# A change to a kernel

A Trainium2 kernel in Tile for eight cores. Each change is traced through the code before it is run; then its result is given, and at the end why.

## The reference

~~~python
import numpy as np
import jax
import jax.numpy as jnp
def _softmax(x, axis=-1):
    return jax.nn.softmax(x, axis=axis)
def _gelu(x):
    return jax.nn.gelu(x, approximate=True)
def _silu(x):
    return jax.nn.silu(x)
def _sigmoid(x):
    return jax.nn.sigmoid(x)
def _layernorm(x, axis=-1, eps=1e-05):
    m = jnp.mean(x, axis=axis, keepdims=True)
    v = jnp.var(x, axis=axis, keepdims=True)
    return (x - m) / jnp.sqrt(v + eps)
def _scatter_add(tgt, idx, src, axis=0):
    return tgt.at[idx].add(src)
def _segment_sum(src, seg, n):
    return jax.ops.segment_sum(src, seg, n)
kernel_name = 'mk_xattn_seq_d1_seqx_r4_088bf2'
def setup_float32(seed: int=0):
    np.random.seed(seed)
    _w = jnp.asarray
    def _rec_inputs():
        import jax
        import jax.numpy as jnp
        _rk = jax.random.key(0)
        x = -0.000719 + 1.001 * jax.random.normal(jax.random.fold_in(_rk, 1), (8, 112, 320), jnp.float32)
        _lenS = 112 - jax.random.randint(jax.random.fold_in(_rk, 7), (8,), 0, max(1, 112 // 4) + 1, jnp.int32)
        _lenS2 = 375 - jax.random.randint(jax.random.fold_in(_rk, 8), (8,), 0, max(1, 375 // 4) + 1, jnp.int32)
        _ctx_2048P = jax.random.normal(jax.random.fold_in(_rk, 11), (8, 16, 512), jnp.float32)
        _ctx_2048c = jax.random.dirichlet(jax.random.fold_in(_rk, 511), 0.3 * jnp.ones((16,), jnp.float32), (8, 375))
        _ctx_2048t = jnp.einsum('bsk,bkd->bsd', _ctx_2048c, _ctx_2048P)
        _ctx_2048t = _ctx_2048t * jax.lax.rsqrt(jnp.mean(jnp.square(_ctx_2048t)) + 1e-12) * 0.953939
        ctx_2048 = 0.00257118 + 0.99863 * (_ctx_2048t + 0.3 * jax.random.normal(jax.random.fold_in(_rk, 611), (8, 375, 512), jnp.float32))
        fside_S_0 = jax.random.uniform(jax.random.fold_in(_rk, 12), (112,), jnp.float32, 0.0, 0.999706)
        return (x, ctx_2048, fside_S_0)
    x, ctx_2048, fside_S_0 = _rec_inputs()
    def _L0_xattn_setup():
        import jax, jax.numpy as jnp
        import numpy as np
        HEADS = 20
        NUM_TOKENS = 4
        IP_SCALE = 1.0
        SEM_SCALE = 0.5
        RESCALE = 1.0
        EPS = 1e-12
        def _l2norm(x, axis=-1):
            n = jnp.sqrt(jnp.sum(x * x, axis=axis, keepdims=True))
            return x / jnp.maximum(n, EPS)
        key = jax.random.key(0)
        ks = jax.random.split(key, 10)
        B, S, C = (2, 256, 320)
        T, E = (81, 512)
        inp = {'hidden_states': jax.random.normal(ks[0], (B, S, C), jnp.float32), 'encoder_hidden_states': jax.random.normal(ks[1], (B, T, E), jnp.float32), 'spatial_mask': jax.random.uniform(ks[2], (S,), jnp.float32), 'W_q': jax.random.normal(ks[3], (C, C), jnp.float32) * C ** (-0.5), 'W_k': jax.random.normal(ks[4], (E, C), jnp.float32) * E ** (-0.5), 'W_v': jax.random.normal(ks[5], (E, C), jnp.float32) * E ** (-0.5), 'W_k_ip': jax.random.normal(ks[6], (E, C), jnp.float32) * E ** (-0.5), 'W_v_ip': jax.random.normal(ks[7], (E, C), jnp.float32) * E ** (-0.5), 'W_out': jax.random.normal(ks[8], (C, C), jnp.float32) * C ** (-0.5), 'b_out': jnp.zeros((C,), jnp.float32)}
        return inp
    _L0_xattn_all = _L0_xattn_setup()
    _L0_xattn_in = {k: v for k, v in _L0_xattn_all.items() if k in ('W_q', 'W_k', 'W_v', 'W_k_ip', 'W_v_ip', 'W_out', 'b_out')}
    del _L0_xattn_all
    return {'x': x, 'ctx_2048': ctx_2048, 'fside_S_0': fside_S_0, 'L0_xattn_W_q': _L0_xattn_in['W_q'], 'L0_xattn_W_k': _L0_xattn_in['W_k'], 'L0_xattn_W_v': _L0_xattn_in['W_v'], 'L0_xattn_W_k_ip': _L0_xattn_in['W_k_ip'], 'L0_xattn_W_v_ip': _L0_xattn_in['W_v_ip'], 'L0_xattn_W_out': _L0_xattn_in['W_out'], 'L0_xattn_b_out': _L0_xattn_in['b_out']}
def reference_float32(x, ctx_2048, fside_S_0, L0_xattn_W_q, L0_xattn_W_k, L0_xattn_W_v, L0_xattn_W_k_ip, L0_xattn_W_v_ip, L0_xattn_W_out, L0_xattn_b_out):
    import jax
    import jax.numpy as jnp
    def _L0_xattn_ref(hidden_states, encoder_hidden_states, spatial_mask, W_q, W_k, W_v, W_k_ip, W_v_ip, W_out, b_out):
        import jax, jax.numpy as jnp
        import numpy as np
        HEADS = 20
        NUM_TOKENS = 4
        IP_SCALE = 1.0
        SEM_SCALE = 0.5
        RESCALE = 1.0
        EPS = 1e-12
        def _l2norm(x, axis=-1):
            n = jnp.sqrt(jnp.sum(x * x, axis=axis, keepdims=True))
            return x / jnp.maximum(n, EPS)
        B, S, C = hidden_states.shape
        H = HEADS
        Dh = C // H
        attn_scale = Dh ** (-0.5)
        residual = hidden_states
        text_ehs = encoder_hidden_states[:, :-NUM_TOKENS]
        ip_ehs = encoder_hidden_states[:, -NUM_TOKENS:]
        def heads(x):
            return x.reshape(B, -1, H, Dh).transpose(0, 2, 1, 3)
        q = heads(hidden_states @ W_q)
        k_t = heads(text_ehs @ W_k)
        v_t = heads(text_ehs @ W_v)
        scores_t = jnp.einsum('bhsd,bhtd->bhst', q, k_t) * attn_scale
        probs_t = jax.nn.softmax(scores_t, axis=-1)
        text_out = jnp.einsum('bhst,bhtd->bhsd', probs_t, v_t)
        text_out = text_out.transpose(0, 2, 1, 3).reshape(B, S, C)
        k_ip = heads(ip_ehs @ W_k_ip)
        v_ip = heads(ip_ehs @ W_v_ip)
        attn_scores = jnp.einsum('bhsd,bhnd->bhsn', q, k_ip) * attn_scale
        qsem = jnp.einsum('bhst,bte->bhse', probs_t, text_ehs)
        qsem = _l2norm(qsem)
        ip_n = _l2norm(ip_ehs)
        sem = jnp.einsum('bhse,bne->bhsn', qsem, ip_n)
        sem = jax.lax.stop_gradient(sem)
        fused = attn_scores + SEM_SCALE * sem
        probs_ip = jax.nn.softmax(fused, axis=-1)
        probs_ip = probs_ip * spatial_mask[None, None, :, None]
        ip_out = jnp.einsum('bhsn,bhnd->bhsd', probs_ip, v_ip)
        ip_out = ip_out.transpose(0, 2, 1, 3).reshape(B, S, C)
        out = text_out + IP_SCALE * ip_out
        out = out @ W_out + b_out
        out = out + residual
        return out / RESCALE
    x = _L0_xattn_ref(x, ctx_2048, fside_S_0, L0_xattn_W_q, L0_xattn_W_k, L0_xattn_W_v, L0_xattn_W_k_ip, L0_xattn_W_v_ip, L0_xattn_W_out, L0_xattn_b_out)
    return x
_drawn_inputs = setup_float32
def setup_float32(seed=0):
    import zlib
    import numpy as np
    out = dict(_drawn_inputs(seed))
    spreads = {'L0_xattn_b_out': (0.0, 0.1)}
    factors = {}
    for name, (base, spread) in spreads.items():
        noise = np.random.default_rng([zlib.crc32(name.encode()), seed]).standard_normal(out[name].shape)
        drawn = base * np.exp(spread * noise) if base else spread * noise
        out[name] = jnp.asarray(drawn.astype(out[name].dtype))
    for name, factor in factors.items():
        out[name] = (out[name] * factor).astype(out[name].dtype)
    return out
def setup_inputs():
    return {k: jnp.asarray(v).astype(jnp.bfloat16) for k, v in setup_float32(0).items()}
def reference(**inputs):
    out = reference_float32(**{k: v.astype(jnp.float32) for k, v in inputs.items()})
    return jax.tree.map(lambda v: v.astype(jnp.bfloat16), out)
~~~

## The kernel

This version passes the check below.

~~~python
import numpy as np
import ml_dtypes
from concourse import mybir
from concourse.libnrt import PhysicalAddress, get_dma_mask_from_physical, logical_to_physical_core_id
BF = mybir.dt.bfloat16
F32 = mybir.dt.float32
ACT = mybir.ActivationFunctionType
ALU = mybir.AluOpType
AX = mybir.AxisListType
ET = mybir.EngineType
S, C, T, E = 112, 320, 375, 512
H, DH, NT = 20, 16, 4
TX = T - NT
TP = 384
TCH = [(0, 128), (128, 128), (256, 115)]
TROW = [128, 128, 119]
COFF = [0, 128, 192]
CORES = ("core_a", "core_b", "hbm")
BANK = 2048
W4 = 4 * S
QP = W4 + 16
OP = 8 * S + 16
SLOT = lambda h: h - 16 if h >= 16 else h + 4
VCH = [(4, 8), (12, 8), (0, 4)]
G1H = 12
BROW = 96
LO, HI = 1e-15, 1e15
AW = DH + 2 * NT + 1
SEM, DEN, EIP = DH, DH + NT, DH + NT + 1
NF = 13
GC = NF * H
GOOD = int(np.float32(GC * S).view(np.int32))
def input_shard_spec():
    return {"x": (CORES, None, None), "ctx_2048": (CORES, None, None)}
def _consts():
    m = np.zeros((128, 10), np.float32)
    p = np.arange(128)
    m[:, 0] = 0.25 * ((p // 16) % 2 == 0)
    m[:, 1] = 0.25 * ((p // 16) % 2 == 1)
    m[p, 2 + p // 16] = 1.0
    return m
def _ip_rows():
    v = np.zeros((NT, H, AW), np.float32)
    for m in range(NT):
        v[m, :, EIP + m] = 1.0
    return v.reshape(NT, H * AW)
def kernel(tc, ins, outs):
    nc = tc.nc
    x, ctx, fs = ins["x"], ins["ctx_2048"], ins["fside_S_0"]
    wq, wk, wv = ins["L0_xattn_W_q"], ins["L0_xattn_W_k"], ins["L0_xattn_W_v"]
    wki, wvi, wo, bo = (ins["L0_xattn_W_k_ip"], ins["L0_xattn_W_v_ip"],
                        ins["L0_xattn_W_out"], ins["L0_xattn_b_out"])
    out = outs[0]
    cst_d = nc.inline_tensor(_consts().astype(ml_dtypes.bfloat16), name="cst")
    ipr_d = nc.inline_tensor(_ip_rows().astype(ml_dtypes.bfloat16), name="ip_rows")
    V, A, P, M = nc.vector, nc.scalar, nc.gpsimd, nc.tensor
    with tc.sbuf_pool(name="sb", bufs=1) as sb, tc.psum_pool(name="ps", bufs=1) as ps:
        def st(shape, dt, name):
            return sb.tile(shape, dt, name=name)
        cnt = [0]
        def pt(bank, shape, dt=F32):
            cnt[0] += 1
            return ps.tile(shape, dt, name=f"ps{cnt[0]}", tag=f"ps{cnt[0]}", offset=bank * BANK)
        cst = st([128, 10], BF, "cst_s")
        hm = st([128, 2], F32, "hm")
        ident = st([128, 128], BF, "ident")
        cx = st([128, 3, E], BF, "cx")
        xs = st([S, C], BF, "xs")
        wqs = st([128, 3, TP], BF, "wqs")
        wos = st([128, 3, C], BF, "wos")
        wks = st([128, 4, C], BF, "wks")
        wvs = st([128, 4, C], BF, "wvs")
        wkis = st([128, 4, C], BF, "wkis")
        wvis = st([128, 4, TP], BF, "wvis")
        fss = st([S, 1], BF, "fss")
        warm = st([128, 512], BF, "warm")
        tiny = st([128, 1], F32, "tiny")
        textT = st([128, 4, TP], BF, "textT")
        xT = st([128, 3, S], BF, "xT")
        qB = st([128, 2, 3, S], BF, "qB")
        kT = st([128, 3, TP], BF, "kT")
        G = st([128, 3, T], BF, "G")
        VA = st([128, 3, H, AW], BF, "VA")
        ones = st([128, 128], BF, "ones")
        eall = st([128, 3, 3, OP], BF, "eall")
        pall = st([128, 5, 3, QP], BF, "pall")
        vB = st([128, 3, 128], BF, "vB")
        ipn = st([128, NT], F32, "ipn")
        ipr = st([128, NT], F32, "ipr")
        ipp = st([128, 3, NT], F32, "ipp")
        gw = [st([128, T - i * 128], BF, f"gw{i}") for i in range(2)]
        gm = [st([S, NF * G1H], BF, f"gm{g}") for g in range(2)]
        bad = st([1, 1], F32, "bad")
        cnts = st([1, NF * G1H], F32, "cnts")
        en = [st([S, TX], BF, f"en{i}") for i in range(2)]
        mx = st([S, H], F32, "mx")
        sc = st([S, T], F32, "sc")
        ipsq = st([128, 4, NT], BF, "ipsq")
        cm = st([128, H], F32, "cm")
        ipa = st([S, H, NT], F32, "ipa")
        vw = st([128, C], BF, "vw")
        txt = st([S, H, DH], BF, "txt")
        pip = st([S, 128], BF, "pip")
        fsf = st([S, 1], F32, "fsf")
        txtT = st([128, 3, S], BF, "txtT")
        pipT = st([128, S], BF, "pipT")
        mine = st([S, C], BF, "mine")
        safe = st([S, C], BF, "safe")
        r4 = lambda w: w[:, :].rearrange("(c p) f -> p c f", p=128)
        for i, q in ((0, nc.sync), (1, nc.scalar), (2, nc.sync)):
            n = TROW[i]
            q.dma_start(out=cx[0:n, i, :], in_=ctx[0, i * 128:i * 128 + n, :])
        nc.scalar.dma_start(out=wks[:], in_=r4(wk))
        nc.sync.dma_start(out=xs[:], in_=x[0])
        nc.sync.dma_start(out=cst[:], in_=cst_d[:, :])
        nc.sync.dma_start(out=wqs[:, 0:2, 0:C], in_=wq[0:256, :].rearrange("(c p) f -> p c f", p=128))
        nc.sync.dma_start(out=wqs[64:128, 2, 0:C], in_=wq[256:320, :])
        nc.sync.dma_start(out=wkis[:], in_=r4(wki))
        nc.sync.dma_start(out=wvs[:], in_=r4(wv))
        nc.sync.dma_start(out=wvis[:, :, 0:C], in_=r4(wvi))
        nc.sync.dma_start(out=wos[:, 0:2, :], in_=wo[0:256, :].rearrange("(c p) f -> p c f", p=128))
        nc.sync.dma_start(out=wos[0:64, 2, :], in_=wo[256:320, :])
        nc.sync.dma_start(out=fss[:], in_=fs[:].unsqueeze(1))
        nc.sync.dma_start(out=VA[115:119, 2, :, :], in_=ipr_d[:, :].rearrange("p (h d) -> p h d", h=H))
        V.memset(warm[:], 0.0)
        V.memset(tiny[:], 1.0)
        P.memset(ident[:], 1.0)
        P.affine_select(ident[:], ident[:], pattern=[[-1, 128]], compare_op=ALU.is_equal, fill=0.0,
                        base=0, channel_multiplier=1)
        P.memset(textT[:, :, T:TP], 0.0)
        for i in range(2):
            P.memset(gw[i][:, 0:128], 1.0)
            P.memset(gw[i][:, 128:TX - i * 128], 2.0)
            P.memset(gw[i][:, TX - i * 128:], 1.0)
        P.memset(wqs[0:64, 2, :], 0.0)
        P.memset(wvis[:, :, C:], 0.0)
        P.memset(ones[:], 1.0)
        P.memset(cm[:], -0.5)
        P.tensor_copy(hm[:], cst[:, 0:2])
        P.tensor_copy(wqs[:, :, C:], wqs[:, :, 256:C])
        for i, n in ((slice(0, 2), 128), (2, TCH[2][1])):
            P.memset(VA[0:n, i, :, DEN:DEN + 1], 1.0)
            P.memset(VA[0:n, i, :, EIP:], 0.0)
        P.memset(eall[:, 0:2, :, 8 * S:], 0.0)
        P.memset(eall[:, 2, :, W4:W4 + 16], 0.0)
        P.memset(vB[:], 0.0)
        P.memset(pall[:, :, :, W4:], 0.0)
        P.memset(wos[64:128, 2, :], 0.0)
        P.memset(gm[1][:], 0.0)
        P.memset(pip[:], 0.0)
        P.memset(vw[:], 0.0)
        P.memset(pip[:, BROW:BROW + 1], 1.0)
        nc.sync.dma_start(out=vw[BROW:BROW + 1, :], in_=bo[:].unsqueeze(0))
        with tc.manual_schedule(engines={ET.PE, ET.Activation, ET.DVE, ET.Pool}):
            A.preload_act_table_set("natural_log_exp_and_others")
            A.activation(tiny[:], tiny[:], ACT.Exp)
            wp = pt(7, [128, 512])
            for w in (512, 512, 512, 512, 256):
                M.matmul(wp[:, 0:w], lhsT=warm[:, 0:128], rhs=warm[:, 0:w], start=True, stop=True)
            for i in range(3):
                n = TROW[i]
                if i == 0:
                    halves = [(pt(0, [128, 4, 128], BF), 0, 4, V.tensor_copy)]
                else:
                    halves = [(pt(2 * i - 1, [128, 2, 128], BF), 0, 2, V.tensor_copy),
                              (pt(2 * i, [128, 2, 128], BF), 2, 2, A.copy)]
                for p, c0, nc_, ev in halves:
                    for c in range(c0, c0 + nc_):
                        M.transpose(p[:, c - c0, 0:n], cx[0:n, i, c * 128:(c + 1) * 128], ident[0:n, 0:n])
                    ev(textT[:, c0:c0 + nc_, i * 128:i * 128 + n], p[:, :, 0:n])
            def cols(w, c, j):
                return w[:, c, 128 * j:128 * j + 128]
            def kt(j, b):
                p = pt(b, [128, TX])
                for c in range(4):
                    M.matmul(p[:], lhsT=cols(wks, c, j), rhs=textT[:, c, 0:TX], start=c == 0, stop=c == 3)
                V.tensor_copy(kT[:, j, 0:TX], p[:])
            def kt2(ba, bb):
                pa, pb = pt(ba, [128, 128]), pt(bb, [128, TX - 128])
                for p, lo, t0, t1 in ((pa, 0, 0, 128), (pb, 64, 128, TX)):
                    for c in range(4):
                        M.matmul(p[lo:lo + 64, :], lhsT=wks[:, c, 256:C], rhs=textT[:, c, t0:t1], start=c == 0, stop=c == 3)
                A.copy(kT[0:64, 2, 0:128], pa[0:64, :])
                V.tensor_copy(kT[64:128, 2, 128:TX], pb[64:128, :])
            def gram(i, b, p=None, spans=None, end=True):
                o, n = TCH[i]
                p = p or pt(b, [128, T - o])
                for t0, t1 in spans or ((o, T),):
                    for c in range(4):
                        M.matmul(p[0:n, t0 - o:t1 - o], lhsT=textT[:, c, o:o + n], rhs=textT[:, c, t0:t1],
                                 start=c == 0, stop=c == 3)
                if not end:
                    return p
                if i < 2:
                    V.tensor_tensor(G[0:n, i, o:], p[0:n, :], gw[i][0:n, :], ALU.mult)
                else:
                    V.tensor_copy(G[0:n, i, o:], p[0:n, :])
            def ipnorm():
                n2p = pt(2, [128, NT])
                for c in range(4):
                    M.matmul(n2p[:], lhsT=ones[:], rhs=ipsq[:, c, :], start=c == 0, stop=c == 3)
                V.tensor_scalar(ipn[:], n2p[:], 1e-24, 4.0, ALU.max, ALU.mult)
                P.tensor_tensor(ipr[:], ipn[:], cm[:, 0:NT], ALU.pow)
            def rnd(*steps):
                p = pt(0, [128, 4, 512])
                for k, (o, i) in enumerate(steps):
                    for r in range(2 if (o, i) == (2, 2) else 0, 4):
                        t = r // 2 if (o, i) == (2, 0) else i
                        n = TROW[t]
                        M.matmul(p[0:n, r, 2 * S * k:2 * S * (k + 1)].rearrange("p (e s) -> p e s", e=2),
                                 lhsT=kT[32 * r:32 * r + 32, o, t * 128:t * 128 + n],
                                 rhs=qB[32 * r:32 * r + 32, :, o, :], start=True, stop=True)
                for k, (o, i) in enumerate(steps):
                    n = TROW[i]
                    v = p[0:n, 2 if (o, i) == (2, 2) else 0:, 2 * S * k:2 * S * (k + 1)]
                    if o < 2:
                        d = eall[0:n, o, i, 0:8 * S].rearrange("p (r f) -> p r f", r=4)
                    elif i == 0:
                        d = eall[0:n, o, 0:2, 0:W4].rearrange("p i (r f) -> p i r f", r=2)
                        v = v.rearrange("p (i r) f -> p i r f", i=2)
                    else:
                        d = eall[0:n, o, i, 0:W4].rearrange("p (r f) -> p r f", r=2)
                    A.activation(d, v, ACT.Exp)
            def vproj(i, b, ev=A.copy):
                o, n = TCH[i]
                p = pt(b, [128, C])
                for c in range(4):
                    M.matmul(p[0:n, :], lhsT=textT[:, c, o:o + n], rhs=wvs[:, c, :], start=c == 0, stop=c == 3)
                ev(VA[0:n, i, :, 0:DH], p[0:n, :].rearrange("p (h d) -> p h d", h=H))
                P.tensor_tensor(VA[0:n, i, :, SEM:SEM + NT], G[0:n, i, TX:].unsqueeze(1).broadcast_to([n, H, NT]),
                                ipr[0:n, :].unsqueeze(1).broadcast_to([n, H, NT]), ALU.mult)
            def eT(q, i, n):
                b = (q % 2) * W4
                return eall[0:n, q // 2, i, b:b + W4]
            turn = [0]
            def y(q, jj):
                oj, nj = TCH[jj]
                p = pt(4 + turn[0] % 3, [128, W4])
                turn[0] += 1
                for i in range(jj + 1):
                    n = TCH[i][1]
                    M.matmul(p[0:nj, :], lhsT=G[0:n, i, oj:oj + nj], rhs=eT(q, i, n), start=i == 0, stop=i == jj)
                V.tensor_tensor(pall[0:nj, q, jj, 0:W4], eT(q, jj, nj), p[0:nj, :], ALU.mult)
            def av(q, a, rows=TROW):
                a0 = SLOT(4 * q) % G1H
                for h in range(4):
                    b = (q % 2) * W4 + h * S
                    for i in range(3):
                        n = rows[i]
                        M.matmul(a[:, a0 + h, :], lhsT=eall[0:n, q // 2, i, b:b + 128], rhs=VA[0:n, i, 4 * q + h, :], start=i == 0, stop=i == 2)
            def psum(q, i):
                n = TCH[i][1]
                P.tensor_tensor(pall[0:n, q, 0, 0:W4], pall[0:n, q, 0, 0:W4], pall[0:n, q, i, 0:W4], ALU.add)
            def nn(q, a, ii=(0,)):
                a0 = SLOT(4 * q) % G1H
                for h in range(4):
                    for i in ii:
                        n = TCH[i][1]
                        M.matmul(a[:, a0 + h:a0 + h + 1], lhsT=pall[0:n, q, i, h * S:h * S + 128], rhs=ones[0:n, 0:1], start=i == ii[0], stop=i == ii[-1])
            def kip(b):
                p = pt(b, [128, 3, NT])
                for j in range(3):
                    for c in range(4):
                        M.matmul(p[:, j, :], lhsT=wkis[:, c, COFF[j]:COFF[j] + 128], rhs=textT[:, c, TX:T], start=c == 0, stop=c == 3)
                V.tensor_copy(kT[:, :, TX:T], p[:])
            def vip():
                p = pt(7, [128, 3, NT])
                for j in range(3):
                    for c in range(4):
                        M.matmul(p[:, j, :], lhsT=cols(wvis, c, j), rhs=textT[:, c, TX:T], start=c == 0, stop=c == 3)
                V.tensor_copy(ipp[:], p[:])
            def vspread():
                for j, (s0, ns) in enumerate(VCH):
                    n = 16 * ns
                    P.tensor_tensor(
                        vB[0:n, j, s0 * NT:(s0 + ns) * NT].rearrange("p (h m) -> p h m", m=NT),
                        ipp[0:n, j, :].unsqueeze(1).broadcast_to([n, ns, NT]),
                        cst[0:n, 2:2 + ns].unsqueeze(2).broadcast_to([n, ns, NT]), ALU.mult)
            def vwmm(b):
                p = pt(b, [128, C])
                for j in range(3):
                    M.matmul(p[:], lhsT=vB[:, j, :], rhs=wos[:, j, :], start=j == 0, stop=j == 2)
                return lambda: A.copy(vw[0:H * NT, :], p[0:H * NT, :])
            class Grp:
                def __init__(self, g, ab, nb, tag=""):
                    self.g, self.h0, self.nh = g, (0, G1H)[g], (G1H, H - G1H)[g]
                    self.a = pt(ab, [128, self.nh, AW])
                    self.n = pt(nb, [128, self.nh])
                    t = lambda name, shape: st(shape, F32, f"{name}{g}{tag}")
                    self.D2, self.L, self.y, self.dn, self.N = (t(k, [S, self.nh]) for k in ("D2", "L", "y", "dn", "N"))
                    self.sm = t("sm", [S, self.nh, NT])
                    self.E = t("E", [S, self.nh, NT + 1])
                def bc(self, v):
                    return v.unsqueeze(2).broadcast_to([S, self.nh, NT])
                def rsq(self):
                    A.activation(self.L[:], self.n[0:S, :], ACT.Ln)
                    A.activation(self.y[:], self.L[:], ACT.Exp, scale=-0.5)
                def ncopy(self):
                    A.copy(self.N[:], self.n[0:S, :])
                def inv(self):
                    V.reciprocal(self.dn[:], self.a[0:S, :, DEN])
                def text(self):
                    V.tensor_tensor(txt[:, self.h0:self.h0 + self.nh, :], self.a[0:S, :, 0:DH],
                                    self.dn[:].unsqueeze(2).broadcast_to([S, self.nh, DH]), ALU.mult)
                def flag(self, k0, k1):
                    return gm[self.g][:, k0 * self.nh:k1 * self.nh]
                def ecopy(self):
                    A.copy(self.E[:], self.a[0:S, :, DEN:])
                def good_n(self, eng, src, k=(0, 1)):
                    for i in k:
                        eng.tensor_scalar(self.flag(i, i + 1), src, (LO, HI)[i], None, (ALU.is_ge, ALU.is_le)[i])
                def good_e(self, eng, src, k=(0, 1)):
                    for i in k:
                        eng.tensor_scalar(self.flag(2 + 5 * i, 7 + 5 * i).rearrange("p (h m) -> p h m", h=self.nh),
                                          src, (LO, HI)[i], None, (ALU.is_ge, ALU.is_le)[i])
                def good_r(self):
                    P.tensor_tensor(self.D2[:], self.N[:], self.dn[:], ALU.mult)
                    P.tensor_tensor(self.D2[:], self.D2[:], self.dn[:], ALU.mult)
                    P.tensor_scalar(self.flag(12, 13), self.D2[:], 1e-24, None, ALU.is_ge)
                def sem(self):
                    V.tensor_tensor(self.sm[:], self.a[0:S, :, SEM:SEM + NT], self.bc(self.y[:]), ALU.mult)
                def add(self):
                    V.tensor_tensor(self.sm[:], self.sm[:], ipa[:, self.h0:self.h0 + self.nh, :], ALU.add)
                def mul(self):
                    V.tensor_tensor(self.sm[:], self.sm[:], self.a[0:S, :, EIP:], ALU.mult)
                def exp(self):
                    A.activation(self.sm[:], self.sm[:], ACT.Exp)
                def tot(self):
                    V.tensor_reduce(self.L[:], self.sm[:], AX.X, ALU.add)
                def itot(self):
                    V.reciprocal(self.L[:], self.L[:])
                def prob(self):
                    V.scalar_tensor_tensor(pip[:, self.h0 * NT:(self.h0 + self.nh) * NT].rearrange("p (h m) -> p h m", m=NT),
                                           self.sm[:], fsf[:, 0:1], self.bc(self.L[:]), ALU.mult, ALU.mult)
                def safe_y(self):
                    V.tensor_tensor(self.L[:], self.n[0:S, :], self.dn[:], ALU.mult)
                    V.tensor_tensor(self.L[:], self.L[:], self.dn[:], ALU.mult)
                    V.tensor_scalar(self.L[:], self.L[:], 1e-24, None, ALU.max)
                    P.tensor_tensor(self.y[:], self.L[:], cm[0:S, 0:self.nh], ALU.pow)
                    V.tensor_tensor(self.y[:], self.y[:], self.dn[:], ALU.mult)
                def safe_max(self):
                    V.tensor_reduce(self.D2[:], self.sm[:], AX.X, ALU.max)
                    V.tensor_tensor(self.sm[:], self.sm[:], self.bc(self.D2[:]), ALU.subtract)
            tf = txt[:].rearrange("p h d -> p (h d)")
            def res(po):
                for k in range(2):
                    f = slice(160 * k, 160 * k + 160)
                    M.matmul(po[k][:], lhsT=ident[0:S, 0:S], rhs=xs[:, f], start=True, stop=False)
            def acc(po, l, r, stop=False):
                for k in range(2):
                    M.matmul(po[k][:], lhsT=l, rhs=r[:, 160 * k:160 * k + 160], start=False, stop=stop)
            def outT(b, src, dst, eng):
                p = pt(b, [128, len(src), S], BF)
                for j, t in enumerate(src):
                    M.transpose(p[:, j, :], t, ident[0:S, 0:S])
                def evac():
                    for j, t in enumerate(dst):
                        eng(t, p[:, j, :])
                return evac
            pg = gram(0, 7, spans=((0, 256),), end=False)
            V.tensor_tensor(ipsq[:], textT[:, :, TX:T], textT[:, :, TX:T], ALU.mult)
            p = pt(5, [128, 3, S], BF)
            for j in range(3):
                M.transpose(p[:, j, :], xs[:, COFF[j]:COFF[j] + 128], ident[0:S, 0:S])
            V.tensor_copy(xT[:], p[:])
            kt2(0, 1)
            gram(2, 6)
            ipnorm()
            q2, q1 = pt(5, [128, S]), pt(4, [128, 2, S])
            for j in (2, 0, 1):
                for k in range(3):
                    M.matmul(q2[:] if j == 2 else q1[:, j, :], lhsT=cols(wqs, k, j), rhs=xT[:, k, :],
                             start=k == 0, stop=k == 2)
            V.tensor_tensor(qB[:, :, 2, :], q2[:].unsqueeze(1).broadcast_to([128, 2, S]),
                            hm[:].unsqueeze(2).broadcast_to([128, 2, S]), ALU.mult)
            for e in range(2):
                A.activation(qB[:, e, 0:2, :], q1[:], ACT.Copy, scale=hm[:, e:e + 1])
            def outT0():
                return outT(6, [tf[:, 64:192]], [txtT[:, 0, :]], A.copy)
            def outT4():
                return outT(7, [tf[:, 0:128]], [txtT[:, 2, :]], A.copy)
            def outT2():
                return outT(7, [tf[:, 192:320]], [txtT[:, 1, :]], A.copy)
            def outT3():
                return outT(4, [pip[:]], [pipT[:]], V.tensor_copy)
            def proj_last(po):
                acc(po, pipT[:], vw[:], stop=True)
            kip(3)
            gram(0, 7, pg, ((256, T),))
            gram(1, 6)
            rnd((2, 0), (2, 2))
            kt(0, 5)
            vproj(0, 6, V.tensor_copy)
            y(4, 0)
            rnd((0, 0), (0, 1))
            kt(1, 7)
            y(4, 1)
            y(4, 2)
            psum(4, 1)
            rnd((0, 2), (1, 0))
            y(0, 0), y(1, 0)
            psum(4, 2)
            y(0, 1)
            vproj(1, 7)
            y(0, 2)
            rnd((1, 1), (1, 2))
            psum(0, 1)
            y(1, 1)
            y(2, 0)
            psum(0, 2)
            vproj(2, 7)
            psum(1, 1)
            y(1, 2)
            y(3, 0)
            vip()
            y(2, 1)
            psum(1, 2)
            y(3, 1)
            psum(2, 1)
            vspread()
            y(2, 2)
            y(3, 2)
            V.tensor_copy(fsf[:], fss[:])
            g1 = Grp(0, 0, 1)
            g2 = Grp(1, 2, 3)
            for q in (4, 0, 1):
                nn(q, g1.n)
            g1.rsq()
            g1.ncopy()
            g1.good_n(P, g1.N[:])
            for q in (4, 0, 1):
                av(q, g1.a)
            g1.sem()
            g1.exp()
            g1.inv()
            g1.good_r()
            nn(2, g2.n, (0, 2))
            nn(3, g2.n, (0, 1, 2))
            av(2, g2.a)
            av(3, g2.a)
            g2.rsq()
            g1.text()
            g1.mul()
            g1.ecopy()
            g1.good_e(P, g1.E[:])
            g2.good_n(V, g2.n[0:S, :], (0,))
            g1.tot()
            g2.good_n(V, g2.n[0:S, :], (1,))
            outT0_c, outT4_c = outT0(), outT4()
            outT0_c(), outT4_c()
            g2.sem()
            g2.exp()
            g2.ncopy()
            vwc = vwmm(5)
            g1.itot()
            g2.inv()
            g2.good_r()
            g1.prob()
            vwc()
            po = [pt(k, [S, 160]) for k in (0, 1)]
            res(po)
            acc(po, txtT[:, 0, :], wos[:, 0, :])
            acc(po, txtT[:, 2, :], wos[:, 2, :])
            fp = pt(3, [128, NF * G1H])
            M.matmul(fp[:], lhsT=ones[0:S, :], rhs=gm[0][:], start=True, stop=False)
            g2.mul()
            g2.text()
            outT2()()
            g2.tot()
            g2.good_e(V, g2.a[0:S, :, DEN:], (0,))
            g2.itot()
            g2.good_e(V, g2.a[0:S, :, DEN:], (1,))
            g2.prob()
            M.matmul(fp[:], lhsT=ones[0:S, :], rhs=gm[1][:], start=False, stop=True)
            A.activation(cnts[:], fp[0:1, :], ACT.Copy, accum_out=bad[:])
            p1 = outT3()
            acc(po, txtT[:, 1, :], wos[:, 1, :])
            p1()
            proj_last(po)
            V.tensor_copy(mine[:, 0:160], po[0][:])
            A.copy(mine[:, 160:320], po[1][:])
            good = nc.values_load(bad[:].bitcast(mybir.dt.int32), engines=(ET.PE, ET.Activation, ET.DVE, ET.Pool))
            with tc.If(good < GOOD):
                k = 0
                for o in range(3):
                    for r in range(2 if o == 2 else 0, 4):
                        for e in range(2):
                            h = 16 + 2 * (r - 2) + e if o == 2 else 8 * o + 2 * r + e
                            x0 = (2 * (r - 2) + e if o == 2 else 2 * r + e) * S
                            k += 1
                            for r_, b, t0, t1 in ((r - 2, 4, 0, 128), (r, 1, 128, T)) if o == 2 else ((r, 1 + k % 2, 0, T),):
                                p = pt(b, [S, t1 - t0])
                                M.matmul(p[:], lhsT=qB[32 * r_:32 * r_ + 32, e, o, :],
                                         rhs=kT[32 * r_:32 * r_ + 32, o, t0:t1], start=True, stop=True)
                                V.tensor_copy(sc[:, t0:t1], p[:])
                            V.tensor_copy(ipa[:, SLOT(h), :], sc[:, TX:])
                            V.tensor_reduce(mx[:, h:h + 1], sc[:, 0:TX], AX.X, ALU.max)
                            V.tensor_scalar(mx[:, h:h + 1], mx[:, h:h + 1], -1.0, None, ALU.mult)
                            A.activation(en[k % 2][:], sc[:, 0:TX], ACT.Exp, bias=mx[:, h:h + 1])
                            pT = pt(3, [128, 3, S], BF)
                            for i in range(3):
                                c, n = TCH[i]
                                M.transpose(pT[0:n, i, :], en[k % 2][:, c:c + n], ident[0:S, 0:S])
                                V.tensor_copy(eall[0:n, o, i, x0:x0 + S], pT[0:n, i, :])
                s1, s2 = Grp(0, 0, 1, "s"), Grp(1, 2, 3, "s")
                for q in range(5):
                    g = s2 if q in (2, 3) else s1
                    for jj in range(3):
                        y(q, jj)
                    av(q, g.a, [n for _, n in TCH])
                    nn(q, g.n, (0, 1, 2))
                for g in (s1, s2):
                    g.inv()
                    g.safe_y()
                    g.text()
                    g.sem()
                    g.add()
                    g.safe_max()
                    g.exp()
                    g.tot()
                    g.itot()
                    g.prob()
                for f in (outT0, outT4, outT2, outT3):
                    f()()
                po = [pt(k, [S, 160]) for k in (0, 1)]
                res(po)
                for j in range(3):
                    acc(po, txtT[:, j, :], wos[:, j, :])
                proj_last(po)
                for k in range(2):
                    V.tensor_copy(safe[:, 160 * k:160 * k + 160], po[k][:])
                P.tensor_copy(mine[:], safe[:])
        every = st([S, 7, C], BF, "every")
        pieces = ((1,), (2, 3), (4, 5), (6, 7))
        with tc.collective(replica_groups=[list(range(8))], shared_outs=[every[:]], sems=len(pieces)) as cc:
            for arm in tc.SwitchCoreId([ET.Pool, ET.SP]):
                me, node = arm.logical % 8, arm.node_id_4
                phys = [logical_to_physical_core_id(arm.logical - me + r, node) for r in range(8)]
                mask = [get_dma_mask_from_physical(f, phys[0]) for f in phys]
                if me:
                    root = PhysicalAddress.from_phys(phys[0], node_id=node)
                    k = [me in ranks for ranks in pieces].index(True)
                    cc.remote_dma(every[:, me - 1, :], mine[:], remote_sem=cc.sems[k], pid=root.pnc,
                                  routing_id=root.rid, dma_engine_mask=mask[me])
                else:
                    cc.wait_entry_barrier(synchronizes=[every[:]])
                    nc.sync.dma_start(out=out[0], in_=mine[:])
                    for k, ranks in enumerate(pieces):
                        a, b = ranks[0], ranks[-1] + 1
                        cc.wait_inc(cc.sems[k], sum(mask[r].bit_count() for r in ranks), acquire=[every[:, a - 1:b - 1, :]])
                        nc.sync.dma_start(out=out[a:b].rearrange("b s c -> s b c"), in_=every[:, a - 1:b - 1, :])
~~~

## The check

Each version is built for the chip and then run in the instruction-level simulator with its race detector on. The run must end, and the outputs must be finite and agree with the reference within bounds. A version can fail by a data race, a semaphore race, a deadlock, NaN or inf, wrong values, a read of memory that it has not written, or a refusal by the build. The simulator fills memory that was never written with NaN and refuses most reads of bytes that still belong to an earlier tile. Tile gives a tile its slot at its first write; tiles of one tag take their slots in the order in which the code first writes them, while other ready work may be reordered; a deadlock over slots is found when the kernel is built.

## Change 1, to the kernel above

~~~diff
--- before.py
+++ after.py
@@ -24,12 +24,12 @@
 VCH = [(4, 8), (12, 8), (0, 4)]
 G1H = 12
 BROW = 96
-LO, HI = 1e-15, 1e15
+HI = 1e15
 AW = DH + 2 * NT + 1
 SEM, DEN, EIP = DH, DH + NT, DH + NT + 1
-NF = 13
-GC = NF * H
-GOOD = int(np.float32(GC * S).view(np.int32))
+NQ = 7
+NC = NQ * H
+GOOD = int(np.float32(NC).view(np.int32))
 def input_shard_spec():
     return {"x": (CORES, None, None), "ctx_2048": (CORES, None, None)}
 def _consts():
@@ -72,7 +72,6 @@
         wvs = st([128, 4, C], BF, "wvs")
         wkis = st([128, 4, C], BF, "wkis")
         wvis = st([128, 4, TP], BF, "wvis")
-        fss = st([S, 1], BF, "fss")
         warm = st([128, 512], BF, "warm")
         tiny = st([128, 1], F32, "tiny")
         textT = st([128, 4, TP], BF, "textT")
@@ -89,19 +88,20 @@
         ipr = st([128, NT], F32, "ipr")
         ipp = st([128, 3, NT], F32, "ipp")
         gw = [st([128, T - i * 128], BF, f"gw{i}") for i in range(2)]
-        gm = [st([S, NF * G1H], BF, f"gm{g}") for g in range(2)]
+        wt = [st([S, 128], F32, f"wt{k}") for k in range(2)]
         bad = st([1, 1], F32, "bad")
-        cnts = st([1, NF * G1H], F32, "cnts")
+        cnts = st([1, NC], F32, "cnts")
         en = [st([S, TX], BF, f"en{i}") for i in range(2)]
         mx = st([S, H], F32, "mx")
         sc = st([S, T], F32, "sc")
         ipsq = st([128, 4, NT], BF, "ipsq")
         cm = st([128, H], F32, "cm")
+        cm1 = st([S, H], F32, "cm1")
+        fsB = st([128, S], BF, "fsB")
         ipa = st([S, H, NT], F32, "ipa")
         vw = st([128, C], BF, "vw")
         txt = st([S, H, DH], BF, "txt")
         pip = st([S, 128], BF, "pip")
-        fsf = st([S, 1], F32, "fsf")
         txtT = st([128, 3, S], BF, "txtT")
         pipT = st([128, S], BF, "pipT")
         mine = st([S, C], BF, "mine")
@@ -120,10 +120,11 @@
         nc.sync.dma_start(out=wvis[:, :, 0:C], in_=r4(wvi))
         nc.sync.dma_start(out=wos[:, 0:2, :], in_=wo[0:256, :].rearrange("(c p) f -> p c f", p=128))
         nc.sync.dma_start(out=wos[0:64, 2, :], in_=wo[256:320, :])
-        nc.sync.dma_start(out=fss[:], in_=fs[:].unsqueeze(1))
+        nc.sync.dma_start(out=fsB[0:H * NT, :], in_=fs[:].unsqueeze(0).broadcast_to([H * NT, S]))
         nc.sync.dma_start(out=VA[115:119, 2, :, :], in_=ipr_d[:, :].rearrange("p (h d) -> p h d", h=H))
         V.memset(warm[:], 0.0)
         V.memset(tiny[:], 1.0)
+        V.memset(fsB[:], 1.0)
         P.memset(ident[:], 1.0)
         P.affine_select(ident[:], ident[:], pattern=[[-1, 128]], compare_op=ALU.is_equal, fill=0.0,
                         base=0, channel_multiplier=1)
@@ -136,6 +137,9 @@
         P.memset(wvis[:, :, C:], 0.0)
         P.memset(ones[:], 1.0)
         P.memset(cm[:], -0.5)
+        P.memset(cm1[:], -1.0)
+        P.memset(wt[0][:], 1.0)
+        P.memset(wt[1][:], 1e-9)
         P.tensor_copy(hm[:], cst[:, 0:2])
         P.tensor_copy(wqs[:, :, C:], wqs[:, :, 256:C])
         for i, n in ((slice(0, 2), 128), (2, TCH[2][1])):
@@ -146,7 +150,6 @@
         P.memset(vB[:], 0.0)
         P.memset(pall[:, :, :, W4:], 0.0)
         P.memset(wos[64:128, 2, :], 0.0)
-        P.memset(gm[1][:], 0.0)
         P.memset(pip[:], 0.0)
         P.memset(vw[:], 0.0)
         P.memset(pip[:, BROW:BROW + 1], 1.0)
@@ -287,36 +290,32 @@
                     self.a = pt(ab, [128, self.nh, AW])
                     self.n = pt(nb, [128, self.nh])
                     t = lambda name, shape: st(shape, F32, f"{name}{g}{tag}")
-                    self.D2, self.L, self.y, self.dn, self.N = (t(k, [S, self.nh]) for k in ("D2", "L", "y", "dn", "N"))
+                    self.D2, self.y, self.ln = (t(k, [S, self.nh]) for k in ("D2", "y", "ln"))
+                    self.K = t("K", [S, NQ, self.nh])
+                    self.N, self.NI, self.D, self.dn, self.L, self.rL, self.r = (self.K[:, k, :] for k in range(NQ))
                     self.sm = t("sm", [S, self.nh, NT])
-                    self.E = t("E", [S, self.nh, NT + 1])
                 def bc(self, v):
                     return v.unsqueeze(2).broadcast_to([S, self.nh, NT])
                 def rsq(self):
-                    A.activation(self.L[:], self.n[0:S, :], ACT.Ln)
-                    A.activation(self.y[:], self.L[:], ACT.Exp, scale=-0.5)
+                    A.activation(self.ln[:], self.n[0:S, :], ACT.Ln)
+                    A.activation(self.y[:], self.ln[:], ACT.Exp, scale=-0.5)
                 def ncopy(self):
-                    A.copy(self.N[:], self.n[0:S, :])
+                    A.copy(self.N, self.n[0:S, :])
                 def inv(self):
-                    V.reciprocal(self.dn[:], self.a[0:S, :, DEN])
+                    V.reciprocal(self.dn, self.a[0:S, :, DEN])
                 def text(self):
                     V.tensor_tensor(txt[:, self.h0:self.h0 + self.nh, :], self.a[0:S, :, 0:DH],
-                                    self.dn[:].unsqueeze(2).broadcast_to([S, self.nh, DH]), ALU.mult)
-                def flag(self, k0, k1):
-                    return gm[self.g][:, k0 * self.nh:k1 * self.nh]
-                def ecopy(self):
-                    A.copy(self.E[:], self.a[0:S, :, DEN:])
-                def good_n(self, eng, src, k=(0, 1)):
-                    for i in k:
-                        eng.tensor_scalar(self.flag(i, i + 1), src, (LO, HI)[i], None, (ALU.is_ge, ALU.is_le)[i])
-                def good_e(self, eng, src, k=(0, 1)):
-                    for i in k:
-                        eng.tensor_scalar(self.flag(2 + 5 * i, 7 + 5 * i).rearrange("p (h m) -> p h m", h=self.nh),
-                                          src, (LO, HI)[i], None, (ALU.is_ge, ALU.is_le)[i])
-                def good_r(self):
-                    P.tensor_tensor(self.D2[:], self.N[:], self.dn[:], ALU.mult)
-                    P.tensor_tensor(self.D2[:], self.D2[:], self.dn[:], ALU.mult)
-                    P.tensor_scalar(self.flag(12, 13), self.D2[:], 1e-24, None, ALU.is_ge)
+                                    self.dn.unsqueeze(2).broadcast_to([S, self.nh, DH]), ALU.mult)
+                def dcopy(self):
+                    A.copy(self.D, self.a[0:S, :, DEN])
+                def ratio(self):
+                    P.tensor_tensor(self.NI, self.N, cm1[:, 0:self.nh], ALU.pow)
+                    P.tensor_tensor(self.r, self.D, self.D, ALU.mult)
+                    P.tensor_tensor(self.r, self.r, self.NI, ALU.mult)
+                def sums(self, fp, c0, c1):
+                    k = NQ - 1
+                    M.matmul(fp[:, c0:c0 + k * self.nh], lhsT=wt[0][:], rhs=self.K[:, 0:k, :], start=True, stop=True)
+                    M.matmul(fp[:, c1:c1 + self.nh], lhsT=wt[1][:], rhs=self.r, start=True, stop=True)
                 def sem(self):
                     V.tensor_tensor(self.sm[:], self.a[0:S, :, SEM:SEM + NT], self.bc(self.y[:]), ALU.mult)
                 def add(self):
@@ -326,18 +325,18 @@
                 def exp(self):
                     A.activation(self.sm[:], self.sm[:], ACT.Exp)
                 def tot(self):
-                    V.tensor_reduce(self.L[:], self.sm[:], AX.X, ALU.add)
+                    V.tensor_reduce(self.L, self.sm[:], AX.X, ALU.add)
                 def itot(self):
-                    V.reciprocal(self.L[:], self.L[:])
+                    V.reciprocal(self.rL, self.L)
                 def prob(self):
-                    V.scalar_tensor_tensor(pip[:, self.h0 * NT:(self.h0 + self.nh) * NT].rearrange("p (h m) -> p h m", m=NT),
-                                           self.sm[:], fsf[:, 0:1], self.bc(self.L[:]), ALU.mult, ALU.mult)
+                    V.tensor_tensor(pip[:, self.h0 * NT:(self.h0 + self.nh) * NT].rearrange("p (h m) -> p h m", m=NT),
+                                    self.sm[:], self.bc(self.rL), ALU.mult)
                 def safe_y(self):
-                    V.tensor_tensor(self.L[:], self.n[0:S, :], self.dn[:], ALU.mult)
-                    V.tensor_tensor(self.L[:], self.L[:], self.dn[:], ALU.mult)
-                    V.tensor_scalar(self.L[:], self.L[:], 1e-24, None, ALU.max)
-                    P.tensor_tensor(self.y[:], self.L[:], cm[0:S, 0:self.nh], ALU.pow)
-                    V.tensor_tensor(self.y[:], self.y[:], self.dn[:], ALU.mult)
+                    V.tensor_tensor(self.L, self.n[0:S, :], self.dn, ALU.mult)
+                    V.tensor_tensor(self.L, self.L, self.dn, ALU.mult)
+                    V.tensor_scalar(self.L, self.L, 1e-24, None, ALU.max)
+                    P.tensor_tensor(self.y[:], self.L, cm[0:S, 0:self.nh], ALU.pow)
+                    V.tensor_tensor(self.y[:], self.y[:], self.dn, ALU.mult)
                 def safe_max(self):
                     V.tensor_reduce(self.D2[:], self.sm[:], AX.X, ALU.max)
                     V.tensor_tensor(self.sm[:], self.sm[:], self.bc(self.D2[:]), ALU.subtract)
@@ -382,7 +381,7 @@
             def outT2():
                 return outT(7, [tf[:, 192:320]], [txtT[:, 1, :]], A.copy)
             def outT3():
-                return outT(4, [pip[:]], [pipT[:]], V.tensor_copy)
+                return outT(4, [pip[:]], [pipT[:]], lambda o, i: V.tensor_tensor(o, i, fsB[:], ALU.mult))
             def proj_last(po):
                 acc(po, pipT[:], vw[:], stop=True)
             kip(3)
@@ -420,20 +419,18 @@
             vspread()
             y(2, 2)
             y(3, 2)
-            V.tensor_copy(fsf[:], fss[:])
             g1 = Grp(0, 0, 1)
             g2 = Grp(1, 2, 3)
             for q in (4, 0, 1):
                 nn(q, g1.n)
             g1.rsq()
             g1.ncopy()
-            g1.good_n(P, g1.N[:])
             for q in (4, 0, 1):
                 av(q, g1.a)
             g1.sem()
+            g1.inv()
+            g1.dcopy()
             g1.exp()
-            g1.inv()
-            g1.good_r()
             nn(2, g2.n, (0, 2))
             nn(3, g2.n, (0, 1, 2))
             av(2, g2.a)
@@ -441,41 +438,38 @@
             g2.rsq()
             g1.text()
             g1.mul()
-            g1.ecopy()
-            g1.good_e(P, g1.E[:])
-            g2.good_n(V, g2.n[0:S, :], (0,))
+            g1.ratio()
             g1.tot()
-            g2.good_n(V, g2.n[0:S, :], (1,))
+            g1.itot()
+            g1.prob()
             outT0_c, outT4_c = outT0(), outT4()
-            outT0_c(), outT4_c()
             g2.sem()
+            g2.inv()
+            outT0_c()
             g2.exp()
+            g2.text()
+            outT4_c()
             g2.ncopy()
+            g2.dcopy()
+            g2.ratio()
             vwc = vwmm(5)
-            g1.itot()
-            g2.inv()
-            g2.good_r()
-            g1.prob()
             vwc()
+            g2.mul()
+            g2.tot()
+            g2.itot()
+            g2.prob()
+            outT2()()
             po = [pt(k, [S, 160]) for k in (0, 1)]
             res(po)
             acc(po, txtT[:, 0, :], wos[:, 0, :])
             acc(po, txtT[:, 2, :], wos[:, 2, :])
-            fp = pt(3, [128, NF * G1H])
-            M.matmul(fp[:], lhsT=ones[0:S, :], rhs=gm[0][:], start=True, stop=False)
-            g2.mul()
-            g2.text()
-            outT2()()
-            g2.tot()
-            g2.good_e(V, g2.a[0:S, :, DEN:], (0,))
-            g2.itot()
-            g2.good_e(V, g2.a[0:S, :, DEN:], (1,))
-            g2.prob()
-            M.matmul(fp[:], lhsT=ones[0:S, :], rhs=gm[1][:], start=False, stop=True)
-            A.activation(cnts[:], fp[0:1, :], ACT.Copy, accum_out=bad[:])
+            fp = pt(3, [128, NQ * H])
             p1 = outT3()
             acc(po, txtT[:, 1, :], wos[:, 1, :])
+            g1.sums(fp, 0, 6 * H)
+            g2.sums(fp, 6 * G1H, 6 * H + G1H)
             p1()
+            V.tensor_scalar(cnts[:], fp[0:1, :], HI, 0.0, ALU.is_le, ALU.add, accum_out=bad[:])
             proj_last(po)
             V.tensor_copy(mine[:, 0:160], po[0][:])
             A.copy(mine[:, 160:320], po[1][:])
~~~

### Trace

1. The hunks, in order.
 - Constants: `LO`, `NF`, `GC` go. `NQ = 7` and `NC = NQ * H` = 140 arrive, and `GOOD` becomes the int32 bits of 140.0.
 - Tiles: `fss`, `gm` and `fsf` go. `wt` (two, [112,128] F32), `cm1` [112,20] F32 and `fsB` [128,112] BF arrive; `cnts` becomes [1,140].
 - Loads: the `fss` DMA becomes a broadcast DMA into `fsB[0:80, :]`.
 - Memsets: `V.memset(fsB[:], 1.0)`, `cm1` to -1.0, `wt[0]` to 1.0, `wt[1]` to 1e-9. The `gm[1]` memset goes.
 - `Grp`: one tile `K` [112,7,nh] holds N, NI, D, dn, L, rL and r. `ratio`, `dcopy` and `sums` replace the flags. `prob` loses the mask factor.
 - `outT3`: the bank-4 evacuation now multiplies by `fsB`.
 - Tail: the order of group calls changes. `fp` in bank 3 is [128,140], and a `tensor_scalar` with `accum_out=bad[:]` counts.

2. Names. Does any surviving line use `LO`, `NF`, `GC`, `fss`, `fsf`, `gm`, `flag`, `good_*` or `ecopy`? The printed tail and the safe branch use only `inv`, `safe_y`, `text`, `sem`, `add`, `safe_max`, `exp`, `tot`, `itot`, `prob`, all still defined. `NC` differs from `nc` by case, and `cnts` uses it as a width only. `self.ln` replaces `self.L` inside `rsq`.

3. Who writes `K` before `sums` reads it? For g1, `ncopy` writes slot 0 (N), `ratio` slot 1 (NI) and slot 6 (r), `dcopy` slot 2, `inv` slot 3, `tot` slot 4 and `itot` slot 5. All of these calls stand before `g1.sums`. For g2 the same six calls appear before `g2.sums`. The safe groups never call `sums`, and they write `dn`, `L` and `rL` before reading them. No slot that is read is left unwritten.

4. `fp` columns. g1 with nh = 12: the first matmul writes 0:72, the second 120:132. g2 with nh = 8: 72:120 and 132:140. The union is 0:140 without a gap. 560 bytes fit in one 2 KiB bank.
 The four matmuls all have `start=True`, and on the PSUM page of the Trainium skill such a matmul clears written-bits over the bank but not data. Each column is written once and never accumulated on, so the cleared bits harm nothing.

5. Operands of `sums`. Both sides are F32 in SBUF from partition 0, K = 112, M = 128. The output is a flat [128,72] slice while the right side is [112,6,12]. Is that refused? `rnd` rearranges its output to match a three-dimensional right side, so a shape check is conceivable. The element counts agree at 72, and whether the builder compares more than that is not shown in the printed lines. This stays a small risk of a refusal.

6. The count. With N, 1/N, D, 1/D, L and 1/L each summed over 112 rows and compared with 1e15, and D²/N scaled by 1e-9, ordinary data give 140 ones. `bad` collects 140.0, equal to `GOOD`. Scores are near unit spread after the 0.25 factor, so sums of exponentials stay far below 1e15. The branch is then not entered. One PSUM input for VectorE is legal.

7. Pool and PSUM. `ratio` reads only `self.N`, `cm1`, `self.D` and `self.NI`, all in SBUF. N and D were copied by ScalarE from PSUM first. Nothing on GpSimd touches PSUM.

8. Banks in the tail. `po` takes banks 0 and 1 after `g1.a` and `g1.n`. The last readers of those (`dcopy`, `text`, `mul`, `rsq`, `ncopy`) are issued before and do not depend on `po`. `fp` takes bank 3 after `g2.n`, read by `rsq` and `ncopy`. `outT2` reuses bank 7 after `outT4_c()`. PE waits for `g2.prob` at `outT3`; VectorE reaches `g2.prob` before `p1()`, so no cycle closes.

9. The mask. `prob` now writes the plain probabilities to `pip`, and the mask must come from `fsB` in `lambda o, i: V.tensor_tensor(o, i, fsB[:], ALU.mult)`. After the transpose, rows 0 to 79 are (head, token) and the columns are the 112 positions, so a row of `fs` broadcast over 80 partitions is the right factor. Row 96 carries the bias row's ones and needs 1.0. Rows 80 to 127 do need the memset.

10. What does `fsB` hold at that read? The load `nc.sync.dma_start(out=fsB[0:H * NT, :], ...)` stands in the list of loads, before the `VA[115:119, 2, :, :]` load. `V.memset(fsB[:], 1.0)` comes later, after `V.memset(warm[:], 0.0)` and `V.memset(tiny[:], 1.0)`. The memset covers all 128 partitions, including the 80 just loaded.
 The two writes overlap, so Tile tracks a write after write in program order: the memset on VectorE waits for the DMA and then replaces the mask with 1.0. No race remains, since the dependency orders them, and no later line writes `fsB`.

11. Do other loads with memsets have the same order? The bias load into `vw[BROW:BROW + 1, :]` follows `P.memset(vw[:], 0.0)`. `wqs` loads 64:128 of chunk 2 and clears 0:64. `VA` loads rows 115:119 of chunk 2 and clears 0:115. `wos` loads 0:64 and clears 64:128. Only `fsB` has an overlapping memset after its load.

12. Size of the error. At the `outT3` evacuation every factor is 1.0, so the image-token part enters unmasked. The mask is uniform on 0 to about 1, hence 1 minus the mask has rms near 0.58. The image part is a weighted mean of four values of about unit spread, roughly 0.5 to 0.6 rms. The deviation before `W_out` is then about 0.3, and `W_out` roughly keeps norms. Outputs are of spread a little above 1, so the result is off by about a quarter, far beyond bf16 rounding. All values stay finite.

13. Weighing. The overwritten mask is certain on every schedule, and it changes every core's output. The only thing that could come earlier is a refusal of the flat output slice in `sums`, which the printed lines do not establish. The forecast is finite outputs that disagree with the reference, because `fsB` is all ones when `pipT` is made.

Verdict before the run: it gives wrong values (chance of passing: 3 in 100).

### Result

The version gave wrong values.

~~~text
AssertionError: relative error 3.271266e-01 > 2e-2
assert 0.3271266191559502 < 0.02
~~~

## Trying a fix

Step 10 found it: the `fsB` memset follows its load. The message's relative error of 3.271266e-01 against 2e-2 is the deviation that step 12 estimated at about a quarter. The repair must load rows 0 to 79 after the memset; step 11 leaves no other load to mend.

~~~diff
--- before.py
+++ after.py
@@ -121,9 +121,9 @@
         nc.sync.dma_start(out=wos[:, 0:2, :], in_=wo[0:256, :].rearrange("(c p) f -> p c f", p=128))
         nc.sync.dma_start(out=wos[0:64, 2, :], in_=wo[256:320, :])
-        nc.sync.dma_start(out=fsB[0:H * NT, :], in_=fs[:].unsqueeze(0).broadcast_to([H * NT, S]))
         nc.sync.dma_start(out=VA[115:119, 2, :, :], in_=ipr_d[:, :].rearrange("p (h d) -> p h d", h=H))
         V.memset(warm[:], 0.0)
         V.memset(tiny[:], 1.0)
         V.memset(fsB[:], 1.0)
+        nc.sync.dma_start(out=fsB[0:H * NT, :], in_=fs[:].unsqueeze(0).broadcast_to([H * NT, S]))
         P.memset(ident[:], 1.0)
         P.affine_select(ident[:], ident[:], pattern=[[-1, 128]], compare_op=ALU.is_equal, fill=0.0,
~~~

The load now waits for the memset, so rows 0 to 79 of `fsB` keep the mask and row 96 keeps the 1.0 of the bias, in both branches. No tile, bank or semaphore is added, and the memset waits for nothing, so no cycle arises. The count of 140 does not depend on the mask. What remains is a smaller numerical fault hidden under the first error, which seems unlikely. Chance of passing: 93 in 100.

The patched version passed the check.

The pass confirms that the mask now reaches `pipT` and that the check finds no second fault on these inputs; the patched version was not run on a chip. The patch cures the fault and keeps the whole change: it moves one load behind the memset that overlaps it. The "must" before the patch is too strict: two writes that do not overlap, the mask on rows 0 to 95 and the constant on rows 96 to 127, should do as well (not run), since rows 80 to 95 of the transposed `pip` are zero. The run does not show whether the safe branch was entered, so its use of `fsB` is not proven.

## Why change 1 failed

Tile takes overlapping writes to one tile in the order in which the code issues them, so the last written stays; the rule comes from its access history. Before the change the mask had no such pair: `fss` was filled by its load alone, and `prob` multiplied by its copy `fsf`. A chip running the same ordered program would also give unmasked output (not run).

The trace in hindsight. The forecast was right by the right cause. Steps 9 and 10 decided it and hold: `fsB` became the only carrier of the mask, and its full memset came after its load.

Step 2 is false in one detail: its list of ten methods fits the safe branch only. The tail also calls `rsq`, `ncopy`, `dcopy`, `mul`, `ratio` and `sums`; all of them are defined, so its conclusion stands. Step 7's "reads only" leaves out `self.r`, which `ratio` reads back in its third line; it too is in SBUF, so the conclusion stands. Step 12's "off by about a quarter" was a rough guess, below the measured error.

Step 11's "Only `fsB`" holds when each load is set against the memsets: `wqs`, `wos`, `VA` and `wvis` are disjoint, and `vw` is loaded after its memset. Step 5 left the flat [128,72] output against [112,6,12] to the builder; the run reached the value check, and the patched version keeps that matmul, so the doubt is settled. Step 6's untaken branch is not shown by the results.

To carry over. Where two writes to one tile overlap, a load and a memset or any other pair, check that the one whose bytes a later read needs comes last in the code before that read, since Tile keeps the written order and the last write stays.
